# A change to a kernel

A Trainium2 kernel in raw Bass. Each change is traced through the code before it is run; then its result is given, and at the end why.

## The inputs

From the reference program:

~~~python
kernel_name = 'mk_metaformer_d4_conv_nchw256_r4_406051'
~~~

The reference program's inputs, by name, type and shape:

~~~text
x: float32 [8, 64, 16, 16]
L0_conv_Wq: float32 [64, 64]
L0_conv_bq: float32 [64]
L0_conv_Wk: float32 [64, 64]
L0_conv_bk: float32 [64]
L0_conv_Wv: float32 [128, 64]
L0_conv_bv: float32 [128]
L0_conv_Wf: float32 [64, 64]
L0_conv_bf: float32 [64]
L0_conv_bn_gamma: float32 [64]
L0_conv_bn_beta: float32 [64]
L0_conv_bn_mean: float32 [64]
L0_conv_bn_var: float32 [64]
L0_ffn_router_w: float32 [8, 64]
L0_ffn_w1: float32 [8, 64, 64]
L0_ffn_b1: float32 [8, 64]
L0_ffn_w2: float32 [8, 64, 64]
L0_ffn_b2: float32 [8, 64]
L1_conv_qkv_w: float32 [192, 64]
L1_conv_qkv_b: float32 [192]
L1_conv_fc_w: float32 [4, 4]
L1_conv_fc_b: float32 [4]
L1_conv_ln_g: float32 [16]
L1_conv_ln_b: float32 [16]
L1_conv_proj_w: float32 [64, 64]
L1_conv_proj_b: float32 [64]
L1_ffn_gate_w: float32 [64, 16]
L1_ffn_gate_b: float32 [16]
L1_ffn_w1: float32 [16, 64, 128]
L1_ffn_w2: float32 [16, 64, 128]
L1_ffn_w3: float32 [16, 128, 64]
L2_conv_phi_w: float32 [24, 256]
L2_conv_phi_b: float32 [24]
L2_conv_rms_w: float32 [256]
L2_conv_alpha_pre: float32 [1]
L2_conv_alpha_post: float32 [1]
L2_conv_alpha_res: float32 [1]
L2_conv_conv_w: float32 [64, 64, 3, 3]
L2_conv_conv_b: float32 [64]
L2_ffn_router_w: float32 [8, 64]
L2_ffn_w1: float32 [8, 64, 64]
L2_ffn_b1: float32 [8, 64]
L2_ffn_w2: float32 [8, 64, 64]
L2_ffn_b2: float32 [8, 64]
L3_conv_codebook: float32 [256, 64]
L3_ffn_gate_w: float32 [64, 8]
L3_ffn_gate_b: float32 [8]
L3_ffn_W1: float32 [8, 64, 128]
L3_ffn_b1: float32 [8, 128]
L3_ffn_W2: float32 [8, 128, 64]
L3_ffn_b2: float32 [8, 64]
~~~

## The kernel

This version passes the check below. Parts that the changes do not touch are left out, as marked.

~~~python
import concourse.bass as bass
from concourse import mybir
from contextlib import ExitStack
B, C, H, W = 8, 64, 16, 16
P = 128
NT = B * H * W // P
HALF = NT // 2
NPIX = H * W
DILS = (1, 2, 4, 8)
PADX = 8
CODES = 256
EPS_C, EPS_T = 1e-6, 1e-5
# ... lines 13 to 16 left out
PACKS = {
    "x": [("xT", P, NT * C)],
    "c0": [("wqkv", P, 256), ("bqkv", P, 256), ("ident", P, P), ("headmask", P, 128),
           ("headmean", P, P), ("blockmask", P, 16), ("wf", P, 64), ("bf", P, 64), ("bng", P, 64), ("bnb", P, 64),
           ("bnm", P, 64), ("bnv", P, 64)],
    "c1": [("xR", P, NT * C)],
    "r": [("rw0", P, 8), ("rw1", P, 16), ("rw2", P, 8), ("rw3", P, 8), ("gb1", P, 16), ("gb3", P, 8),
          ("b1_0", P, 4), ("b1_2", P, 4), ("b1_3", P, 8), ("b2_0", 16, 64), ("b2_2", 16, 64), ("b2_3", 16, 64),
          ("rank8", P, 8), ("rank16", P, 16)],
# ... lines 26 to 32 stand in the diff
    "m2": [("w1_2", P, 512)],
    "m3": [("w1_3", P, 1024), ("w2_3", P, 512)],
}
STAGED = ("m0", "m1", "m2", "m3")
WSCALE = 64.0
CSCALE = 16.0
SPREAD = [0, 2]
DIRECT = [1, 3]
SPLIT = [("r", "rw0"), ("m0", "w1_0"), ("r", "rw1"), ("m1", "w1_1"),
         ("m1", "wu_1"), ("m1", "w2_1"), ("l2", "convw"), ("r", "rw2"), ("m2", "w1_2"), ("l2", "cbT"),
         ("r", "rw3"), ("m3", "w1_3"), ("m3", "w2_3")]
SPLIT_COLS = 512
PACK_OF = {name: pk for pk, name in SPLIT}
HIGHS = ["w1_1", "wu_1", "w2_1", "w1_3", "rw0", "w1_0", "rw1", "rw2", "w1_2", "rw3", "w2_3",
         "convw", "cbT"]
POOL_LOWS = ["convw", "cbT"]
# ... lines 49 to 54 left out
def pack_columns(spec):
    at, where = 0, {}
    for name, rows, cols in spec:
        where[name] = (at, rows, cols)
        at += cols
    return where, at
def metaformer(nc: bass.Bass, dram, codebook, out):
    fp32, fp16, i32, u32 = mybir.dt.float32, mybir.dt.float16, mybir.dt.int32, mybir.dt.uint32
# ... lines 63 to 66 left out
    with ctx:
        def sb(name, shape, dt=fp32):
            return ctx.enter_context(nc.sbuf_tensor(name, shape, dt))
        def sem(name):
            return ctx.enter_context(nc.semaphore(name))
        packs, K = {}, {}
        kvx_mem = sb("kvx_mem", [P, 3 * (NT + 2 * PADX) * 2 * C])
        staged_at = NT * 256
        for pk, spec in PACKS.items():
            where, width = pack_columns(spec)
            if pk in STAGED:
                packs[pk] = kvx_mem[:, staged_at:staged_at + width]
                staged_at += width
            else:
                packs[pk] = sb("pack_" + pk, [P, width])[:, :]
            for name, (at, rows, cols) in where.items():
                K[name] = packs[pk][0:rows, at:at + cols]
        where, width = pack_columns(HALF_PACK)
        packs["half"] = sb("pack_half", [P, width], fp16)[:, :]
        for name, (at, rows, cols) in where.items():
            K[name] = packs["half"][0:rows, at:at + cols]
        at, _, cols = where["sel0"]
        K["sel0_rows"] = packs["half"][0:P, at:at + cols]
        WH, WL = {}, {}
# ... lines 91 to 94 left out
        both = sb("both", [P, 2, NT, C])
        res = both[:, 0, :, :]
        base = sb("base", [P, NT, C])
        xn = sb("xn", [P, NT, C])
# ... lines 99 to 107 left out
        qkv = kvx_mem[:, 0:NT * 256].rearrange("p (t c) -> p t c", c=256)
        big = sb("big", [P, 2 * 2304])
# ... lines 110 to 119 left out
        eg = big[:, 2048:3072].rearrange("p (j n) -> p j n", j=4)
        qkg = big[:, 3072:4096].rearrange("p (j n) -> p j n", j=4)
# ... lines 122 to 125 left out
        q1 = sb("q1", [P, NT, C])
# ... lines 127 to 141 left out
        fq = qC[:, :, :].rearrange("p i (t c) -> p (i t) c", c=C)
        stack = kvx_mem[:, 0:3 * NT * P // 2].bitcast(fp16).rearrange("p (r x t) -> p r x t", r=3, t=P)
# ... lines 144 to 153 left out
        sc = sb("sc", [P, 8])
        cbs = sb("cbs", [P, 64])
        cb2 = big[:, 1024:1024 + CODES]
        code_norm = sb("code_norm", [1, 2, CODES], fp16)
        minus = sb("minus", [1, P], fp16)
        nd = kvx_mem[:, 0:NT * CODES].rearrange("p (a c) -> p a c", a=NT)
# ... lines 160 to 166 stand in the diff
        o1 = sb("o1", [P, NT, 16])
        o2 = sb("o2", [P, NT, 16])
        rm = [sb(f"rm{i}", [P, NT]) for i in range(6)]
        c2 = sb("c2", [P, NT, 32], fp16)
        cT = sb("cT", [P, NT * P], fp16)
        b2s = sb("b2s", [P, 2, 64], fp16)
        DEPTH = 8
        HIGH_LAG, LAG, PLAIN_LAG = 2, 5, 3
        ring = DEPTH * 512
        g = kvx_mem[:, 0:ring].rearrange("p (a c) -> p a c", a=DEPTH)
        gw = kvx_mem[:, ring:2 * ring].rearrange("p (a c) -> p a c", a=DEPTH)
        gh = kvx_mem[:, 2 * ring:5 * ring // 2].bitcast(fp16).rearrange("p (a c) -> p a c", a=DEPTH)
        gl = kvx_mem[:, 5 * ring // 2:3 * ring].bitcast(fp16).rearrange("p (a c) -> p a c", a=DEPTH)
        acc_out = big[:, 0:512].rearrange("p (a n) -> p a n", a=2)
# ... lines 181 to 187 stand in the diff
            "norm_begun kvn_out heads_ready gate_out gmax_ready gexp_ready gated wf_in wf_out "
            "logits_out sub_ready exp_ready comb_ready comb_T comb_act comb_vec b2_ready "
            "h_out act_out cb_out weighted out_added pair_weighed pair_folded routed b2_both acc_copied acc_T skip_added unit_high unit_low_vec unit_low_pool second_out acc_in "
# ... lines 191 to 197 stand in the diff
        TRN = [x for x in SPL if x != "ln4"]
        units = [m["E"] * m["D2"] // P for m in MOE]
        first_unit = [chunks * sum(units[:m]) for m in range(4)]
        def spreads(m):
            return chunks * sum(units[a] for a in SPREAD if a < m)
        def added_before(m):
# ... lines 204 to 209 left out
        AFTER_MOE = ("ln2", "ln4", "ln6")
# ... lines 211 to 213 left out
        slots = [big[:, 768 * n:768 * n + 768] for n in range(6)] + \
                [pool_prod[:, 768 * n:768 * n + 768] for n in range(3)]
        logit_slots = slots[0:8] + [slots[8]] * 4
        PITCH = (NT + PADX) * C
        queries = kvx_mem[:, 0:NT * C].rearrange("p (x c) -> p x c", c=C)
        def rows3(r, a, x):
            at = PITCH * (1 + 2 * (1, 0, 2).index(r) + a) + C * x
            return kvx_mem[:, at:at + NT * C].rearrange("p (x c) -> p x c", c=C)
        def planes(first, count, tiles, c0, c1):
            plane = first[:, 0:tiles, c0:c1]
            (part, parts), tile, one = plane.ap
            return bass.AP(plane.tensor, plane.offset, [[part, parts], [PITCH, count], tile, one])
        def taps(r, i, a, c0, c1):
            first = rows3(r, a, -DILS[i])[:, :, c0:c1]
            (part, parts), (tile, tiles), (one, cols) = first.ap
            return bass.AP(first.tensor, first.offset,
                           [[part, parts], [DILS[i] * tile, 3], [tile, tiles], [one, cols]])
        @block.sync
# ... lines 232 to 237 stand in the diff
                sp.dma_start(out[:, t, :], res[:, t, :]).then_inc(S["stored"], 16)
            sp.wait_ge(S["stored"], 16 * chunks)
        @block.gpsimd
        def _(pool):
            def scale_weights(names):
                for name in names:
                    pool.wait_ge(loaded[PACK_OF[name]], 16)
# ... lines 245 to 247 left out
            def weight_lows(names):
                for name in names:
# ... lines 250 to 252 left out
                    for at in range(0, cols, SPLIT_COLS):
                        part = slice(at, min(at + SPLIT_COLS, cols))
                        last = nc.gpsimd.tensor_tensor(WL[name][:, part], K[name][:, part], WH[name][:, part],
                                                       ALU.subtract)
# ... lines 257 to 269 left out
            pool.wait_ge(loaded["c0"], 16)
            nc.gpsimd.tensor_tensor(center[:, :], center[:, :], K["ident"], ALU.add).then_inc(S["center_set"], 1)
            nc.gpsimd.tensor_scalar(negid, K["ident"], -1 / WSCALE, 1.0, ALU.mult, ALU.mult)\
# ... lines 273 to 275 left out
            def unit_lows(m):
                for k in range(chunks * units[m]):
                    if low_on_pool(m, k):
                        n = first_unit[m] + k
                        pool.wait_ge(S["unit_high"], added_before(m) + k + 1)
                        nc.gpsimd.tensor_tensor(gl[:, n % DEPTH, :], gw[:, n % DEPTH, :], gh[:, n % DEPTH, :],
                                                ALU.subtract).then_inc(S["unit_low_pool"], 1)
            def plain_lows():
                pool.wait_ge(S["routed"], 1)
                for k in range(chunks * units[3]):
                    if low_on_pool(3, k):
                        n = first_unit[3] + k
                        pool.wait_ge(S["unit_high"], added_before(3) + k + 1)
                        nc.gpsimd.tensor_tensor(gl[:, n % DEPTH, :], g[:, n % DEPTH, :], gh[:, n % DEPTH, :],
                                                ALU.subtract).then_inc(S["unit_low_pool"], 1)
            pool.wait_ge(S["b2_ready"], 1)
            scale_weights(["convw", "cbT"])
            weight_lows(["convw", "cbT"])
# ... lines 294 to 299 left out
            nc.gpsimd.tensor_tensor(cb2, K["cbT"], K["cbT"], ALU.mult).then_inc(S["cb_sq"], 1)
            pool.wait_ge(S["post_ready"], 1)
            nc.gpsimd.tensor_tensor(base[:, :, :], res[:, :, :],
                                    cbs[:, :].unsqueeze(1).broadcast_to([P, NT, C]), ALU.add)\
                .then_inc(S["bias_added"], 1)
            pool.wait_ge(S["bias_added"], 1)
# ... lines 306 to 316 stand in the diff
            for pk in ("c0", "half", "c1", "m0", "l1", "m2", "w2"):
                act.dma_start(packs[pk], dram[pk]).then_inc(loaded[pk], 16)
            def high(name, c, src=xn):
                act.wait_ge(S["src_ready"], chunks * SPL.index(name) + c + 1)
                nc.scalar.activation(xt[:, 4 * c:4 * c + 4, 0, :], src[:, 4 * c:4 * c + 4, :], ACT.Copy)\
                    .then_inc(S["high_ready"], 1)
            def split(name, between=None):
                src = {"stk": stk, "fln": fx}.get(name, xn)
                for c in range(2 if name in AFTER_MOE else 0, chunks):
                    high(name, c, src)
                if between:
                    between()
                if name in TRN:
                    act.wait_ge(S["halves_T"], 2 * TRN.index(name) + 1)
                    nc.scalar.activation(xs[:, 0:1024], bank[6][:, :].bitcast(fp16), ACT.Copy)\
                        .then_inc(S["chan_act"], 1)
            def copy_out(m, c):
# ... lines 334 to 337 left out
                nc.scalar.activation(acc_out[:, c % 2, :], bank[6 + c % 2][:, 0:256], ACT.Copy)\
                    .then_inc(S["acc_copied"], 1)
            def channels_in(half, where):
                act.wait_ge(S["res_T"], half + 1)
                nc.scalar.activation(x_channels[:, 512 * half:512 * half + 512], bank[where][:, :], ACT.Copy)\
# ... lines 343 to 346 left out
            def moe(m):
                cfg = MOE[m]
                E = cfg["E"]
# ... lines 350 to 354 left out
                if m in SPREAD:
                    act.wait_ge(S["comb_T"], 2 * SPREAD.index(m) + 1)
                    nc.scalar.activation(cT[0:2 * E, 0:1024], bank[4][0:2 * E, :].bitcast(fp16), ACT.Copy)\
# ... lines 358 to 406 left out
            def weight_high(name):
                act.wait_ge(loaded[PACK_OF[name]], 16)
                nc.scalar.activation(WH[name], K[name], ACT.Copy, scale=WSCALE).then_inc(S["weight_high"], 1)
# ... lines 410 to 421 left out
            nc.scalar.activation(x_channels[:, 0:512], bank[6][:, :], ACT.Copy).then_inc(S["x_chan"], 1)
            act.wait_ge(S["centred"], 1)
            nc.scalar.activation(wc[:, :], bank[5][:, 0:256], ACT.Copy).then_inc(S["wc_in"], 1)
            act.wait_ge(S["x_T"], 2)
            nc.scalar.activation(x_channels[:, 512:1024], bank[7][:, :], ACT.Copy).then_inc(S["x_chan"], 1)
# ... lines 427 to 450 left out
            nc.scalar.activation(K["qkvw"], bank[0][:, 0:192], ACT.Copy).then_inc(S["wq_in"], 1)
            low_pieces_in(8, 12)
            split("ln1")
            act.wait_ge(loaded["r"], 16)
# ... lines 455 to 458 left out
            for n, (i, r) in enumerate(SHIFTS):
                act.wait_ge(S["shift_out"], n + 1)
                nc.scalar.activation(planes(rows3(r, 0, 0), 2, NT, 16 * i, 16 * i + 16),
                                     bank[4 + n % 4][:, :].rearrange("p (a x c) -> p a x c", a=2, c=16),
                                     ACT.Copy).then_inc(S["shift_in"], 1)
# ... lines 464 to 467 left out
            split("stk")
# ... lines 469 to 472 left out
            split("fln")
            split("ln3")
            moe(1)
            load_table(ACT.Exp)
            split("ln4")
            for x in range(NT):
                if x == 8:
                    act.wait_ge(S["cz_ready"], 1)
                    nc.scalar.activation(hx[:, 8:24], co[:, 8:24], ACT.Exp).then_inc(S["ce_ready"], 1)
                    nc.scalar.activation(hx[:, 0:8], co[:, 0:8], ACT.Exp, scale=-1.0).then_inc(S["ce_ready"], 1)
                act.wait_ge(S["stack_T"], x + 1)
                nc.scalar.activation(stack[:, :, x, :], bank[2 + x % 4][:, 0:3 * P].rearrange("p (r t) -> p r t", r=3),
                                     ACT.Copy).then_inc(S["stack_act"], 1)
            act.wait_ge(S["post_ready"], 1)
            for h in range(2):
                act.wait_ge(S["conv_out"], h + 1)
                nc.scalar.activation(fx[:, 8 * h:8 * h + 8, :], bank[h][:, :].rearrange("p (x c) -> p x c", c=C),
                                     ACT.Copy, scale=sc[:, 5:6]).then_inc(S["conv_scaled"], 1)
            split("ln5")
            moe(2)
            def squares(h):
                nc.scalar.activation(fq[:, 8 * h:8 * h + 8, :], xn[:, 8 * h:8 * h + 8, :], ACT.Square)\
                    .then_inc(S["z_squared"], 1)
            squares(0)
            load_table(ACT.Exp)
            split("ln6", between=lambda: squares(1))
            for x in range(NT):
                act.wait_ge(S["zz_ready"], x // 8 + 1)
                act.wait_ge(S["dot_out"], x // 2 + 1)
# ... lines 502 to 507 stand in the diff
        def _(dve):
            V = nc.vector
            steps = [0]
            def seq(ins):
                steps[0] += 1
                ins.then_inc(S["vec_step"], 1)
                dve.wait_ge(S["vec_step"], steps[0])
            def bc(ap, n):
                return ap.unsqueeze(len(ap.shape)).broadcast_to(list(ap.shape) + [n])
            def row(ap, n):
                return ap.unsqueeze(1).broadcast_to([ap.shape[0], n] + list(ap.shape[1:]))
# ... lines 519 to 532 left out
            def low(name, c, src=xn):
                t = slice(4 * c, 4 * c + 4)
                dve.wait_ge(S["high_ready"], chunks * SPL.index(name) + c + 1)
                V.tensor_tensor(xt[:, t, 1, :], src[:, t, :], xt[:, t, 0, :], ALU.subtract)\
                    .then_inc(S["low_ready"], 1)
            def split(name):
                src = {"stk": stk, "fln": fx}.get(name, xn)
                for c in range(2 if name in AFTER_MOE else 0, chunks):
                    low(name, c, src)
                if name in TRN:
                    dve.wait_ge(S["halves_T"], 2 * TRN.index(name) + 2)
                    V.tensor_copy(xs[:, 1024:2048], bank[7][:, :].bitcast(fp16)).then_inc(S["chan_vec"], 1)
# ... lines 545 to 553 left out
            def moments(x0, x1, eps):
                st, t = bst[:, x0:x1, :], slice(x0, x1)
                V.tensor_tensor(mean[:, t], st[:, :, 1], st[:, :, 4], ALU.add)
                V.tensor_tensor(gap[:, t], st[:, :, 1], st[:, :, 4], ALU.subtract)
# ... lines 558 to 567 left out
            def early_norm(step):
# ... lines 569 to 606 left out
                else:
                    x = slice(4 * (step - 22), 4 * (step - 22) + 4)
                    V.tensor_tensor(xn[:, x, :], xn[:, x, :], bc(rstd[:, x], C), ALU.mult).then_inc(S["src_ready"], 1)
# ... lines 610 to 612 left out
            def code_distance(h):
                t = slice(8 * h, 8 * h + 8)
                dve.wait_ge(S["z_squared"], h + 1)
                seq(V.tensor_reduce(zz[:, t], fq[:, t, :], AX, ALU.add))
                V.tensor_scalar_mul(zz[:, t], zz[:, t], -1.0).then_inc(S["zz_ready"], 1)
# ... lines 618 to 630 left out
            def routing(m):
                cfg = MOE[m]
                E = cfg["E"]
# ... lines 634 to 647 left out
                for h, ((L, _, _, _, _), d) in enumerate(zip(A, D)):
                    dve.wait_ge(S["vec_step"], steps[0] - 1 + h)
                    V.tensor_tensor(L, L, bc(d[0], E), ALU.subtract).then_inc(S["sub_ready"], 1)
# ... lines 651 to 723 left out
            def turned_units(m):
# ... lines 725 to 733 left out
                def add_skip(c):
                    t = slice(4 * c, 4 * c + 4)
                    V.tensor_tensor(res[:, t, :], res[:, t, :], xn[:, t, :], ALU.add).then_inc(S["skip_added"], 1)
# ... lines 737 to 870 left out
            def plain_units(m):
                N, n0 = chunks * units[m], first_unit[m]
                for k in range(N + PLAIN_LAG):
                    if k < N and not low_on_pool(m, k):
                        n = n0 + k
                        dve.wait_ge(S["unit_high"], added_before(m) + k + 1)
                        V.tensor_tensor(gl[:, n % DEPTH, :], g[:, n % DEPTH, :], gh[:, n % DEPTH, :],
                                        ALU.subtract).then_inc(S["unit_low_vec"], 1)
                    if k >= PLAIN_LAG:
                        add_output(m, k - PLAIN_LAG)
            def mix_weights():
                dve.wait_ge(loaded["l1"], 16)
# ... lines 883 to 886 left out
                    last = V.tensor_tensor(mix[q, :], mix[q, :], K["ident"][q, 64 * h:64 * h + 64], ALU.add)
# ... lines 888 to 900 left out
            def phi_sums():
                dve.wait_ge(loaded["l2"], 16)
# ... lines 903 to 905 left out
            dve.wait_ge(loaded["x"], 16)
# ... lines 907 to 913 left out
            dve.wait_ge(loaded["c0"], 16)
# ... lines 915 to 975 left out
            dve.wait_ge(loaded["c1"], 16)
# ... lines 977 to 986 left out
            dve.wait_ge(loaded["r"], 16)
# ... lines 988 to 1027 left out
            for r in range(3):
                V.tensor_tensor(lg[:, :, r, :].rearrange("p a (s x) -> p a s x", s=3),
                                bank[r][:, 0:384].rearrange("p (a s x) -> p a s x", a=8, s=3),
                                lm[:, :].rearrange("p (a x) -> p a x", a=8).unsqueeze(2).broadcast_to([P, 8, 3, 16]),
                                ALU.subtract).then_inc(S["att_sub"], 1)
# ... lines 1033 to 1108 left out
            V.tensor_reduce(xsum[:, :], xn[:, :, :].rearrange("p x c -> p c x"), AX, ALU.add).then_inc(S["xsum_ready"], 1)
# ... lines 1110 to 1116 left out
            dve.wait_ge(S["norm_out"], 1)
            seq(V.tensor_scalar_mul(code_norm[:, 0, :], bank[1][0:1, 0:CODES], WSCALE ** -2))
            V.scalar_tensor_tensor(code_norm[:, 1, :], bank[1][0:1, 0:CODES], WSCALE ** -2, code_norm[:, 0, :],
                                   ALU.mult, ALU.subtract).then_inc(S["norm_set"], 1)
# ... lines 1121 to 1123 left out
            dve.wait_ge(S["ce_ready"], 2)
            M = hx[:, 8:24].rearrange("p (a b) -> p a b", b=4)
            MT = hx[:, 8:24].rearrange("p (a b) -> p b a", b=4)
            for step in range(40):
# ... lines 1128 to 1139 left out
                elif step == 5:
                    V.tensor_scalar_mul(cbs[:, :], K["convb"], sc[:, 3:4]).then_inc(S["post_ready"], 1)
# ... lines 1142 to 1146 left out
            dve.wait_ge(S["conv_added"], 1)
            seq(V.scalar_tensor_tensor(res[:, :, :], xn[:, :, :], sc[:, 4:5], base[:, :, :], ALU.mult, ALU.add))
# ... lines 1149 to 1151 left out
            for n in range(HALF):
                if n == 1:
                    code_distance(1)
                for x in (2 * n, 2 * n + 1):
                    dve.wait_ge(S["nd_ready"], x + 1)
                    V.max(mx8[:, x, :], nd[:, x, :]).then_inc(S["max_ready"], 1)
                for x in (2 * n, 2 * n + 1):
                    dve.wait_ge(S["max_ready"], x + 1)
# ... lines 1160 to 1167 stand in the diff
            rsqrt(rstd[:, 0:NT], veps[:, 0:NT], NT)
            normed(res, 0, NT)
            dve.wait_ge(S["src_ready"], chunks * SPL.index("ln7") + chunks)
            split("ln7")
            moe(3)
        @block.tensor
        def _(pe):
            T = nc.tensor
            ident = K["ident"]
            def transposed(name):
                for j in range(2):
                    if name in AFTER_MOE:
                        pe.wait_ge(S["acc_in"], chunks * SPREAD.index(AFTER_MOE.index(name)) + 3 + j)
                    for x in range(8):
                        if x % 4 == 0:
                            pe.wait_ge(S["low_ready"], chunks * SPL.index(name) + 2 * j + x // 4 + 1)
                        mm = T.transpose(bank[6 + j][:, :].bitcast(fp16)[:, P * x:P * x + P],
                                         xt[:, 8 * j + x, :, :].rearrange("p a c -> p (a c)"), K["identh"])
                    mm.then_inc(S["halves_T"], 1)
            def chan_ready(name):
                pe.wait_ge(S["chan_act"], TRN.index(name) + 1)
                pe.wait_ge(S["chan_vec"], TRN.index(name) + 1)
# ... lines 1190 to 1192 left out
            def keep_warm(n, unused=7):
                for _ in range(n):
                    T.matmul(bank[unused][:, :], xs[:, 0:P], xs[:, 0:512], start=True, stop=True)
            def warm_for_norm(s, n):
                pe.wait_ge(S["norm_begun"], s + 1)
                keep_warm(n, unused=2)
# ... lines 1199 to 1205 left out
            def residual_transposed(half, where):
                for i in range(4):
# ... lines 1208 to 1213 left out
                    mm = T.transpose(bank[where][:, P * i:P * i + P], res[:, t:t + 2, :], ident)
                mm.then_inc(S["res_T"], 1)
            def project_raw(n):
# ... lines 1217 to 1222 left out
                for h in range(2):
                    q = slice(64 * h, 64 * h + 64)
                    mm = T.matmul(bank[2 * (n % 3) + h][:, 0:192], x_channels[q, P * n:P * n + P], K["qkvw"][q, :],
                                  start=True, stop=True)
                mm.then_inc(S["kv1_out"], 1)
            def moe(m):
                cfg = MOE[m]
                E, U = cfg["E"], units[m]
# ... lines 1231 to 1235 left out
                def first(k):
# ... lines 1237 to 1247 left out
                    for name, dst in names:
                        T.matmul(dst[:, :], WH[name][:, P * un:P * un + P], x, start=True, stop=False)
                        mm = T.matmul(dst[:, :], WL[name][:, P * un:P * un + P], x, start=False, stop=True)
                    mm.then_inc(S["h_out"], 1)
# ... lines 1252 to 1257 left out
                def second(k):
                    n, c, un = n0 + k, k // U, k % U
                    out_bank, at = (bank[4 + k // 2 % 4], 256 * (k % 2)) if m == 1 else (bank[4 + k % 4], 0)
# ... lines 1261 to 1269 left out
                    for part, a in ((gh, 0), (gl, 1)):
# ... lines 1271 to 1273 left out
                        for t in range(4):
                            for b, w in ((0, WH), (1, WL)):
                                mm = T.matmul(out_bank[:, at + 64 * t:at + 64 * t + 64],
# ... lines 1277 to 1281 left out
                    mm.then_inc(S["second_out"], 1)
                def tile_pairs(ap):
                    return ap.rearrange("p (u h k) -> p h u k", h=2, k=P)
                def turned_second(k):
# ... lines 1286 to 1296 left out
                    for h in range(2):
                        mm = T.matmul(acc[64 * h:64 * h + 64, 0:256], K[f"w2_{m}"][:, 64 * un:64 * un + 64],
                                      tile_pairs(gw[:, n % DEPTH, :])[:, h], start=False, stop=(un == U - 1),
                                      skip_group_check=True)
                    mm.then_inc(S["second_out"], 1)
                def turn_back(c):
                    done = SPREAD.index(m) * chunks + c
                    pe.wait_ge(S["acc_copied"], done + 1)
                    for u in range(2):
                        mm = T.transpose(bank[6 + c % 2][:, 256 + P * u:256 + P * u + P],
                                         acc_out[:, c % 2, P * u:P * u + P], ident)
                    mm.then_inc(S["acc_T"], 1)
# ... lines 1309 to 1311 left out
                else:
                    split_weights(f"w1_{m}")
                    pe.wait_ge(loaded["w2"], 16)
                for x in range(NT):
                    mm = project(bank[5][:, E * x:E * x + E], x, f"rw{m}")
                mm.then_inc(S["logits_out"], 1)
# ... lines 1318 to 1320 left out
                if m in SPREAD:
                    for j in range(2):
                        pe.wait_ge(S["comb_ready"], 2 * SPREAD.index(m) + j + 1)
                        for x in range(8):
                            mm = T.transpose(bank[4 + j][0:2 * E, :].bitcast(fp16)[:, P * x:P * x + P],
                                             c2[:, 8 * j + x, 0:2 * E], K["identh"])
                        mm.then_inc(S["comb_T"], 1)
# ... lines 1328 to 1375 left out
            pe.wait_ge(loaded["c0"], 16)
            pe.wait_ge(loaded["x"], 16)
            for j in range(2):
                for i in range(4):
                    mm = T.transpose(bank[6 + j][:, P * i:P * i + P],
                                     K["xT"][:, P * (4 * j + i):P * (4 * j + i) + P], ident)
                mm.then_inc(S["x_T"], 1)
# ... lines 1383 to 1386 left out
            def whole_weights(n):
                name, piece, where = LOW_PIECES[n]
                pe.wait_ge(loaded[PACK_OF[name]], 16)
# ... lines 1390 to 1398 left out
            for n in range(8):
# ... lines 1400 to 1403 left out
                for h in range(2):
                    q = slice(64 * h, 64 * h + 64)
                    mm = T.matmul(bank[2 * (n % 3) + h][:, 0:256], x_channels[q, P * n:P * n + P], wc[q, :],
                                  start=True, stop=True)
                mm.then_inc(S["qkv_out"], 1)
            pe.wait_ge(loaded["half"], 16)
# ... lines 1410 to 1416 left out
            for j in range(4):
                if j % 2 == 0:
                    pe.wait_ge(S["qk_normed"], j // 2 + 1)
                for e in range(2):
                    for h in range(2):
                        tt = 2 * (2 * j + e) + h
                        for a in range(2):
                            q = slice(64 * h + 32 * a, 64 * h + 32 * a + 32)
                            mm = T.matmul(bank[4][q, 64 * j:64 * j + 64], qkv[:, tt, 64 + 32 * a:96 + 32 * a],
                                          qkv[:, tt, 128 + 64 * a:192 + 64 * a], start=(j == 0 and e == 0),
                                          stop=(j == 3 and e == 1), skip_group_check=True)
            mm.then_inc(S["kv_out"], 1)
            pe.wait_ge(S["weight_low_act"], 4)
            for i in range(HALF):
                if i % 4 == 0:
                    pe.wait_ge(S["qk_normed"], 3 + i // 4)
                mm = T.transpose(bank[6 + i // 4][:, P * (i % 4):P * (i % 4) + P],
                                 q1[:, 2 * i:2 * i + 2, :], ident)
                if i % 4 == 3:
                    mm.then_inc(S["q_T"], 1)
# ... lines 1437 to 1440 left out
            for n, (bd, b0) in enumerate(((bdg, 2), (bdc, 0))):
# ... lines 1442 to 1444 left out
                for j in range(4):
                    mm = T.matmul(bank[b0 + j // 2][:, 256 * (j % 2):256 * (j % 2) + 256], bd[:, j, :, :].rearrange("p a c -> p (a c)"),
                                  qC[:, 2 * j:2 * j + 2, :], start=True, stop=True)
                    if j % 2 == 1:
                        mm.then_inc(S["gate_out"], 1)
# ... lines 1450 to 1456 left out
            for j in range(2):
                for x in range(8):
                    for h in range(2):
                        q = slice(64 * h, 64 * h + 64)
                        mm = T.matmul(bank[2 + j][q, 64 * x:64 * x + 64],
                                      qkg[q, :, :].rearrange("p j (y x) -> p (j y) x", x=W)[:, :, 8 * j + x],
                                      wfs[q, :], start=False, stop=True, skip_group_check=True)
                mm.then_inc(S["wf_out"], 1)
            pe.wait_ge(loaded["l1"], 16)
# ... lines 1466 to 1482 left out
            for n, (i, r) in enumerate(SHIFTS):
                if n >= 4:
                    pe.wait_ge(S["shift_in"], n - 3)
                at = P * (2 * i + r // 2)
# ... lines 1487 to 1489 left out
            for n, r in enumerate(SUMMED_BY_TENSOR):
# ... lines 1491 to 1493 left out
                for c in range(8):
                    for e, part in enumerate(parts):
                        mm = T.matmul(bank[r][:, width * e:width * e + width], ident,
                                      part.rearrange("p (a c q) -> p a c q", c=8, q=48)[:, :, c, :],
                                      start=(c == 0 and e == 0), stop=(c == 7), skip_group_check=True)
                mm.then_inc(S["logit_summed"], 1)
            keep_warm(17, unused=3)
            for m in range(11):
                pe.wait_ge(S["value_product"], m + 1)
                for s in range(3):
                    mm = T.matmul(bank[2 + m // 3][:, 0:256], ident, slots[m % 9][:, 256 * s:256 * s + 256],
                                  start=(m % 3 == 0 and s == 0), stop=((m % 3 == 2 or m == 10) and s == 2))
                mm.then_inc(S["tap_row_summed"], 1)
            for name, weight, done in (("stk", "mix", "mix_out"), ("fln", "projs", "proj_out")):
                if name == "stk":
                    keep_warm(6, unused=6)
                else:
                    pe.wait_ge(S["fsq_ready"], 1)
                    keep_warm(12, unused=2)
                transposed(name)
                chan_ready(name)
                for x in range(NT):
                    mm = project(bank[x // 8][:, 64 * (x % 8):64 * (x % 8) + 64], x, weight)
                mm.then_inc(S[done], 1)
# ... lines 1518 to 1522 left out
            for x in range(NT):
# ... lines 1524 to 1527 left out
                if x == 1:
                    pe.wait_ge(S["cb_sq"], 1)
                    T.matmul(bank[1][0:1, 0:CODES], K["first64"], cb2, start=True, stop=True)\
                        .then_inc(S["norm_out"], 1)
# ... lines 1532 to 1541 left out
            split_weights("convw")
            pe.wait_ge(S["norm_set"], 1)
            for h in range(2):
                T.matmul(bank[h][:, :], zrow[:, 0:P], zrow[:, :], start=True, stop=False, skip_group_check=True)
            for x in range(NT):
                pe.wait_ge(S["stack_act"], x + 1)
                for x0, x1 in ((max(x - 1, 0), min(x + 2, 8)), (max(x - 1, 8), min(x + 2, NT))):
# ... lines 1549 to 1551 left out
                    for r in range(3):
                        for w in (WH, WL):
                            taps = w["convw"][:, 192 * r + 64 * (x0 - x + 1):192 * r + 64 * (x1 - x + 1)]
                            mm = T.matmul(dst, stack[:, r, x, :], taps, start=False, stop=(x == NT - 1),
                                          skip_group_check=True)
                if x in (8, NT - 1):
                    mm.then_inc(S["conv_out"], 1)
            warm_for_norm(5, 18)
            transposed("ln5")
            moe(2)
            warm_for_norm(6, 14)
            transposed("ln6")
# ... lines 1564 to 1569 stand in the diff
                for x in (2 * n, 2 * n + 1):
                    dst = bank[n % 4][:, 256 * (x % 2):256 * (x % 2) + 256]
                    for a in range(2):
                        T.matmul(dst, minus[:, :], code_norm[:, a, :], start=(a == 0), stop=False)
# ... lines 1574 to 1579 stand in the diff
def kernel(**inputs):
    import numpy as np
    import concourse.bacc as bacc
    from concourse.bass_utils import run_bass_kernel_spmd
    v = {k: np.asarray(a) for k, a in inputs.items()}
    two = lambda a: np.concatenate([a, a], axis=0)
    every = lambda a: np.broadcast_to(a, (P,) + a.shape)
    x = v["x"]
    parts = {"ident": np.eye(P, dtype=np.float32)}
    parts["xT"] = x.reshape(2, 4, C, 2, P).transpose(4, 1, 3, 0, 2).reshape(P, NT * C)
    parts["xR"] = x.transpose(0, 2, 3, 1).reshape(P, NT * C)
    parts["wqkv"] = two(np.concatenate([v["L0_conv_Wq"].T, v["L0_conv_Wk"].T, v["L0_conv_Wv"].T], axis=1))
    parts["bqkv"] = every(np.concatenate([v["L0_conv_bq"], v["L0_conv_bk"], v["L0_conv_bv"]]))
    head = np.arange(64) // 8
    parts["headmask"] = two((head[:, None] == np.arange(128)[None, :] // 16).astype(np.float32))
    parts["headmean"] = (np.arange(P)[:, None] // 8 == np.arange(P)[None, :] // 8).astype(np.float32) / np.float32(8)
    parts["wf"] = two(v["L0_conv_Wf"].T)
    for name, src in (("bf", "bf"), ("bng", "bn_gamma"), ("bnb", "bn_beta"), ("bnm", "bn_mean"), ("bnv", "bn_var")):
        parts[name] = every(v["L0_conv_" + src])
    parts["rank8"] = every(np.arange(8, 0, -1, dtype=np.float32))
    parts["rank16"] = every(np.arange(16, 0, -1, dtype=np.float32))
# ... lines 1601 to 1606 left out
    parts["rw1"], parts["gb1"] = two(v["L1_ffn_gate_w"]), every(v["L1_ffn_gate_b"])
# ... lines 1608 to 1610 left out
    parts["rw3"], parts["gb3"] = two(v["L3_ffn_gate_w"]), every(v["L3_ffn_gate_b"])
# ... lines 1612 to 1615 left out
    parts["qkvw"], parts["qkvb"] = two(v["L1_conv_qkv_w"].T), every(v["L1_conv_qkv_b"])
    b, y = np.arange(P) // H, np.arange(P) % H
    shift = [(b[:, None] == b[None, :]) & (y[:, None] == y[None, :] + r * d) for d in DILS for r in (-1, 1)]
    parts["shift"] = np.stack(shift, axis=1).astype(np.float32).reshape(P, 8 * P)
    parts["fcrep"] = two(np.repeat(v["L1_conv_fc_w"].T, 16, axis=0))
    parts["fcb"] = every(np.repeat(v["L1_conv_fc_b"], 16))
    ch = np.arange(64) % 16
    parts["fcmask"] = two((ch[:, None] == ch[None, :]).astype(np.float32))
# ... lines 1624 to 1629 stand in the diff
    parts["phib"] = every(v["L2_conv_phi_b"])
    parts["alpha"] = every(np.concatenate([np.repeat(v["L2_conv_alpha_" + n], k)
                                           for n, k in (("pre", 4), ("post", 4), ("res", 16))]))
    parts["convw"] = two(v["L2_conv_conv_w"].transpose(1, 2, 3, 0)[:, :, ::-1, :].reshape(64, 576))
    parts["convb"] = every(v["L2_conv_conv_b"])
    parts["cbT"] = two(v["L3_conv_codebook"].T)
    parts["first64"] = (np.arange(P) < 64).astype(np.float32)[:, None]
    parts["blockmask"] = (np.arange(P)[:, None] // 8 == np.arange(16)[None, :]).astype(np.float32)
    parts["identh"] = np.eye(P)
    parts["rowshift"] = np.concatenate([(b[:, None] == b[None, :]) & (y[:, None] == y[None, :] + r)
                                        for r in (-1, 0, 1)], axis=1)
    for name, E, per, size in (("sel0", 8, 2, 1.0), ("sel3", 8, 1, 1.0)):
        expert = np.arange(E // per * P) // (P // per)
        parts[name] = (np.tile(np.arange(E), 2)[:, None] == expert[None, :]) * size
    def pack(spec, dtype):
        where, width = pack_columns(spec)
        a = np.zeros((P, width), dtype)
        for name, (at, rows, cols) in where.items():
            a[0:rows, at:at + cols] = parts[name].astype(dtype) if dtype != np.float32 else parts[name]
# ... lines 1649 to 1651 left out
    for pk, spec in PACKS.items():
        arrays["in_" + pk] = pack(spec, np.float32)
    arrays["in_half"] = pack(HALF_PACK, np.float16)
    arrays["in_codebook"] = np.ascontiguousarray(v["L3_conv_codebook"])
    for name, a in arrays.items():
        dram[name[3:]] = nc.dram_tensor(name, a.shape, mybir.dt.from_np(a.dtype), kind="ExternalInput").ap()
    codebook = dram.pop("codebook")
    out = nc.dram_tensor("out_tokens", (P, NT, C), mybir.dt.float32, kind="ExternalOutput").ap()
    metaformer(nc, dram, codebook, out)
    r = run_bass_kernel_spmd(nc, [arrays], core_ids=[0])
    tokens = r.results[0]["out_tokens"]
    return tokens.reshape(B, H, W, C).transpose(0, 3, 1, 2)
~~~

## The check

Each version is built for the chip and then run in the instruction-level simulator with its race detector on. The run must end, and the outputs must be finite and agree with the reference within bounds. A version can fail by a data race, a semaphore race, a deadlock, NaN or inf, wrong values, a read of memory that it has not written, or a refusal by the build. The simulator fills memory that was never written with NaN and refuses most reads of bytes that still belong to an earlier tile.

## Change 1, to the kernel above

~~~diff
--- before.py
+++ after.py
@@ -26,7 +26,8 @@
     "l1": [("qkvw", P, 192), ("qkvb", P, 192), ("shift", P, 8 * P), ("fcrep", P, 4), ("fcb", P, 64), ("fcmask", P, 64),
            ("lng", P, 1), ("lnb", P, P), ("projw", P, 64), ("projb", P, 64)],
     "l2": [("samebatch", P, P), ("phi", 64, 96), ("rms", 64, 4), ("phib", P, 24), ("alpha", P, 24),
-           ("convw", P, 576), ("convb", P, 64), ("cbT", P, CODES), ("first64", P, 1)],
+           ("convw", P, 576), ("convb", P, 64), ("cbT", P, CODES), ("first64", P, 1),
+           ("codes", P, CODES)],
     "w2": [("w2_0", P, 256), ("w2_2", P, 256)],
     "m0": [("w1_0", P, 512)],
     "m1": [("w1_1", P, 2048), ("wu_1", P, 2048), ("w2_1", P, 1024)],
@@ -160,7 +161,11 @@
         mx8 = sb("mx8", [P, NT, 8])
         ix8 = sb("ix8", [P, NT, 8], u32)
         zz = sb("zz", [P, NT])
-        zq = kvx_mem[:, NT * CODES:NT * (CODES + C)].rearrange("p (t c) -> p t c", c=C)
+        zq = kvx_mem[:, 2 * NT * CODES:2 * NT * CODES + NT * C].rearrange("p (t c) -> p t c", c=C)
+        chosen = kvx_mem[:, NT * CODES:2 * NT * CODES].rearrange("p (a c) -> p a c", a=NT)
+        picked = big[:, 1280:1280 + 4 * 512].rearrange("p (a c) -> p a c", a=4)
+        index = sb("index", [P, NT])
+        book = sb("book", [P, 2, C])
         rl = sb("rl", [P, NT, 16])
         rp = sb("rp", [P, NT, 16])
         rk = sb("rk", [P, NT, 16])
@@ -181,7 +186,7 @@
         b2low = sb("b2low", [16, 65])
         b2both = sb("b2both", [16, 64], fp16)
         bank = [ctx.enter_context(nc.psum_tensor(f"bank{i}", [P, 512], fp32)) for i in range(8)]
-        loaded = {pk: sem("loaded_" + pk) for pk in packs}
+        loaded = {pk: sem("loaded_" + pk) for pk in list(packs) + ["book"]}
         S = {n: sem(n) for n in (
             "vec_step src_ready high_ready low_ready halves_T chan_act chan_vec weight_scaled weight_high weight_low_pool weight_low_vec weight_low_act low_difference "
             "consts_set ones_set negid_set mask4_set center_set centred wc_in x_T x_chan wq_centred wq_in res_T res_chan qkv_out qkv_in sq_ready qk_normed q_T q_chan kv_out kv_sq "
@@ -191,7 +196,7 @@
             "logit_product logit_summed value_product tap_row_summed kv1_out kv1_in shift_out shift_in att_sub att_exp mix_set mix_out pb_out pbias_in "
             "cent_ready fsq_ready proj_out "
             "pads_set stack_T stack_act xsum_ready pool_out phis_ready poolT_in co_out cz_ready "
-            "ce_ready post_ready bias_added conv_out conv_scaled conv_added cb_sq norm_out norm_set z_squared zz_ready dot_out nd_ready max_ready idx_ready gathered0 gathered1 gathered2 gathered3 stored").split()}
+            "ce_ready post_ready bias_added conv_out conv_scaled conv_added cb_sq norm_out norm_set z_squared zz_ready dot_out nd_ready max_ready idx_ready index_in code_chosen choice_T choice_in code_out stored").split()}
         block = ctx.enter_context(nc.Block())
         chunks = 4
         SPL = ["ln1", "stk", "fln", "ln3", "ln4", "ln5", "ln6", "ln7"]
@@ -232,6 +237,8 @@
         def _(sp):
             for pk in ("x", "r", "m1", "l2", "m3"):
                 sp.dma_start(packs[pk], dram[pk]).then_inc(loaded[pk], 16)
+            for a in range(2):
+                sp.dma_start(book[:, a, :], codebook[P * a:P * a + P, :]).then_inc(loaded["book"], 16)
             for c in range(chunks):
                 sp.wait_ge(S["out_added"], added_before(3) + units[3] * (c + 1))
                 t = slice(4 * c, 4 * c + 4)
@@ -306,11 +313,12 @@
             pool.wait_ge(S["conv_scaled"], 2)
             nc.gpsimd.tensor_tensor(base[:, :, :], base[:, :, :], fx[:, :, :], ALU.add).then_inc(S["conv_added"], 1)
             for x in range(NT):
-                pool.wait_ge(S["idx_ready"], x + 1)
-                nc.gpsimd.indirect_dma_start(
-                    out=zq[:, x, :], out_offset=None, in_=codebook,
-                    in_offset=bass.IndirectOffsetOnAxis(ap=ix8[:, x, 0:1], axis=0))\
-                    .then_inc(S[f"gathered{x // 4}"], 16)
+                pool.wait_ge(S["idx_ready"], x // 2 * 2 + 2)
+                if x % 2 == 0:
+                    nc.gpsimd.tensor_copy(index[:, x:x + 2], ix8[:, x:x + 2, 0]).then_inc(S["index_in"], 1)
+                pool.wait_ge(S["index_in"], x // 2 + 1)
+                nc.gpsimd.tensor_scalar(chosen[:, x, :], K["codes"], index[:, x:x + 1], 1.0, ALU.is_equal, ALU.mult)\
+                    .then_inc(S["code_chosen"], 1)
             plain_lows()
         @block.scalar
         def _(act):
@@ -502,6 +510,12 @@
                 nc.scalar.activation(nd[:, x, :], bank[x // 2 % 4][:, 256 * (x % 2):256 * (x % 2) + 256],
                                      ACT.Identity, scale=2.0 / WSCALE, bias=zz[:, x:x + 1])\
                     .then_inc(S["nd_ready"], 1)
+            for n in range(8):
+                act.wait_ge(S["choice_T"], n + 1)
+                if n >= 4:
+                    act.wait_ge(S["code_out"], n - 3)
+                nc.scalar.activation(picked[:, n % 4, :], bank[4 + n % 2][:, :], ACT.Copy)\
+                    .then_inc(S["choice_in"], 1)
             split("ln7")
             moe(3)
         @block.vector
@@ -1160,8 +1174,9 @@
                     V.max_index(ix8[:, x, :], mx8[:, x, :], nd[:, x, :]).then_inc(S["idx_ready"], 1)
             for c in range(chunks):
                 t = slice(4 * c, 4 * c + 4)
-                dve.wait_ge(S[f"gathered{c}"], 16 * 4)
-                seq(V.tensor_tensor(zq[:, t, :], zq[:, t, :], xn[:, t, :], ALU.subtract))
+                dve.wait_ge(S["code_out"], 2 * c + 2)
+                seq(V.tensor_tensor(zq[:, t, :], bank[(6, 7, 1, 3)[c]][:, 0:256]
+                                    .rearrange("p (t c) -> p t c", c=C), xn[:, t, :], ALU.subtract))
                 seq(V.tensor_tensor(zq[:, t, :], zq[:, t, :], xn[:, t, :], ALU.add))
                 seq(V.tensor_tensor(res[:, t, :], res[:, t, :], zq[:, t, :], ALU.add))
                 stats(res, 4 * c, 4 * c + 4, EPS_T, signal=(c == 3))
@@ -1564,6 +1579,27 @@
             chan_ready("ln6")
             split_weights("cbT")
             pe.wait_ge(S["consts_set"], 4)
+            def turn_choice(n):
+                if n >= 2:
+                    pe.wait_ge(S["choice_in"], n - 1)
+                pe.wait_ge(S["code_chosen"], 2 * n + 2)
+                for x in (2 * n, 2 * n + 1):
+                    for a in range(2):
+                        at = 256 * (x % 2) + P * a
+                        mm = T.transpose(bank[4 + n % 2][:, at:at + P], chosen[:, x, P * a:P * a + P], ident)
+                mm.then_inc(S["choice_T"], 1)
+            def pick_codes(n):
+                pe.wait_ge(S["choice_in"], n + 1)
+                if n >= 4:
+                    pe.wait_ge(S["nd_ready"], 16)
+                for x in (2 * n, 2 * n + 1):
+                    for a in range(2):
+                        at = 256 * (x % 2) + P * a
+                        mm = T.matmul(bank[(6, 7, 1, 3)[x // 4]][:, 64 * (x % 4):64 * (x % 4) + 64],
+                                      picked[:, n % 4, at:at + P], book[:, a, :], start=(a == 0), stop=(a == 1))
+                mm.then_inc(S["code_out"], 1)
+            pe.wait_ge(loaded["book"], 32)
+            pe.wait_ge(S["chan_vec"], TRN.index("ln6") + 1)
             for n in range(8):
                 if n >= 4:
                     pe.wait_ge(S["nd_ready"], 2 * (n - 3))
@@ -1574,6 +1610,13 @@
                     for w in (WH, WL):
                         mm = T.matmul(dst, xs[:, P * x:P * x + P], w["cbT"], start=False, stop=(w is WL))
                 mm.then_inc(S["dot_out"], 1)
+            for n in range(9):
+                if n < 8:
+                    turn_choice(n)
+                if n >= 1:
+                    pick_codes(n - 1)
+                if n >= 4:
+                    keep_warm(4, unused=0)
             warm_for_norm(7, 16)
             transposed("ln7")
             moe(3)
@@ -1624,6 +1667,7 @@
     parts["lng"] = np.tile(v["L1_conv_ln_g"], 8)[:, None]
     parts["lnb"] = np.broadcast_to(np.tile(v["L1_conv_ln_b"], 8)[:, None], (P, P))
     parts["projw"], parts["projb"] = two(v["L1_conv_proj_w"].T), every(v["L1_conv_proj_b"])
+    parts["codes"] = every(np.arange(CODES, dtype=np.float32))
     parts["samebatch"] = (b[:, None] == b[None, :]).astype(np.float32)
     parts["phi"] = v["L2_conv_phi_w"].reshape(24, 4, 64).transpose(2, 0, 1).reshape(64, 96)
     parts["rms"] = v["L2_conv_rms_w"].reshape(4, 64).T
~~~

### Trace

1. The diff in order.
 - `l2` gains `("codes", P, CODES)`.
 - `zq` moves to kvx_mem columns 8192–9216. `chosen` takes 4096–8192 and `picked` takes big 1280–3328. `index` [P,16] and `book` [P,2,64] are new tensors.
 - `loaded` gains `book`. `gathered0..3` leave, and `index_in code_chosen choice_T choice_in code_out` arrive.
 - SP adds two codebook DMAs.
 - Pool replaces the gather with an index copy and a comparison.
 - ACT adds eight bank 4/5 copies into `picked`.
 - DVE reads banks 6, 7, 1, 3 instead of gathered rows.
 - PE adds `turn_choice`, `pick_codes`, two waits and a nine-trip loop with `keep_warm`.
 - The host fills `parts["codes"]`.

2. Host and packs. `codes` is 0..255 on every partition, shape [128,256], matching the spec. It follows the 1-column `first64`; any fp32 column starts on a 4-byte multiple. Growth is 1024 + 512 + 64 = 1600 bytes per partition. The whole total cannot be formed from the printed lines, and the growth is small.

3. kvx_mem has 3·32·128 = 12288 columns, so `zq` ending at 9216 fits. Does anything live sit under the new ranges? Staging is m0 4096–4608, m1 4608–9728, m2 9728–10240, m3 10240–11776. `chosen` and `zq` cover only m0 and part of m1, whose weights are read by the weight splits, before expert layer 0. The rings are g 0–4096, gw 4096–8192, gh 8192–10240, gl from 10240. Layer 2's ring readers finish before its output reaches `res`, from which ln6 and the distances derive; the first `chosen` write waits on `idx_ready`, downstream of that. `nd` occupies 0–4096, disjoint from `chosen`.

4. Does layer 3 reuse `gh` while `zq` is being read? The final `zq` read is `seq(V.tensor_tensor(res[:, t, :], res[:, t, :], zq[:, t, :], ALU.add))`, which waits for completion. ln7's normalisation, split, routing and first units follow from that `res`, so ACT's writes of `gh` are ordered later.

5. `picked` at big 1280–3328 starts exactly after `cb2` (1024–1280), and big has 4608 columns. `acc_out` ends at 512; `eg` and `qkg` belong to layer 0, the slots to layer 1. Lines 110–119 may name more views of big and are left out. No printed user of this range is live between ln6 and ln7.

6. Book: each DMA adds 16 to `loaded["book"]`, and PE waits for 32. Could one DMA's partial counts satisfy that? The total is 32, so both must complete in full. The destination `book[:, a, :]` is fresh, and 2·128 rows cover all 256 codes.

7. Pool, x=0: waits `idx_ready` ≥ 2, copies `ix8[:, 0:2, 0]` as u32 to fp32 `index[:, 0:2]`, then waits `index_in` ≥ 1. x=1: the waits are 2 and 1, already met. x=8: 10 and 5. x=15: 16 and 8. DVE increments `idx_ready` once per x, in order, so both indices of a pair exist. The copy and the comparison have a semaphore between them. Codes up to 255 convert exactly. The [P,1] fp32 scalar and SBUF operands suit GpSimd; no PSUM operand is present. `K["codes"]` needs `loaded["l2"]`: `scale_weights(["convw", "cbT"])` ran earlier on Pool with `pool.wait_ge(loaded[PACK_OF[name]], 16)`, and PACK_OF of both is l2. The row is written before use.

8. `turn_choice(0)` waits `code_chosen` ≥ 2 and transposes four fp32 128×128 blocks to bank 4; n=1 uses bank 5; n=2 waits `choice_in` ≥ 1, meaning bank 4 was copied; n=7 waits `choice_in` ≥ 6 and `code_chosen` ≥ 16. Bank 4+n%2 is therefore never overwritten while ACT reads it. `choice_T` is raised on the last transpose, and matmuls finish in program order as the Trainium skill's TensorE page states, so all four blocks are covered. Before this, banks 4 and 5 served layer 2's combine transposes, logits and `spread` matmuls, consumed before ln6.

9. ACT n=0: `choice_T` ≥ 1, copies to `picked` slot 0. n=4: also `code_out` ≥ 1, so pick 0 has read slot 0. n=7: `code_out` ≥ 4, pick 3 has read slot 3. Each slot holds until read.

10. `pick_codes(n)` waits `choice_in` ≥ n+1. Banks: n=0,1 → 6; 2,3 → 7; 4,5 → 1; 6,7 → 3. Banks 6 and 7 were last read by the ln6 split; `chan_ready("ln6")` waits for both `chan_act` and `chan_vec`. Banks 1 and 3 held dot products for n=5 and 7; `pe.wait_ge(S["nd_ready"], 16)` covers all ACT reads. Accumulation: for each x, a=0 starts and a=1 follows immediately in the same columns. Does the next x's start damage its neighbour? The PSUM page says `first_mm` clears bits, not data, and the earlier group is already complete. Sums stay intact.

11. Values: block a transposed gives [code, token]; the matmul contracts codes against `book[:, a, :]`, giving token by 64 channels. One entry of the 256 is 1, so the result is the selected codebook row. Column 64·(x%4) matches the DVE view of 0:256 as four tiles.

12. DVE chunk c waits `code_out` ≥ 2c+2: 2, 4, 6, 8 for banks 6, 7, 1, 3. Each bank is complete at its wait, and PE's later picks go elsewhere. The instruction has one PSUM input, within the rule. Later writes into banks 6 and 7 come from `transposed("ln7")`, which waits for `low_ready`, downstream of all four reads.

13. `keep_warm(4, unused=0)` starts at loop n=4. Bank 0's last useful contents are dots n=4, tokens x=8,9. `turn_choice(4)` has waited `code_chosen` ≥ 10, hence `idx_ready` 10, hence `nd_ready` 10, so ACT has finished with bank 0. Its reads of `xs` precede ln7's rewrite, which follows PE's `halves_T`. `warm_for_norm(7,16)` uses bank 2, covered by the `nd_ready` 16 wait in `pick_codes(4)`.

14. Deadlock? PE issues all eight dots first, and those need only `nd_ready` from ACT's existing loop. ACT finishes its 16 `nd` rows before waiting on `choice_T`. Then trip n=1 needs choices 2,3 and pick 0 needs copy 0; trip n=5 needs copies 3 and 4; copy 4 needs pick 0, already issued in trip 1. Trip 8 only picks 7. DVE finishes all `idx_ready` increments before waiting on `code_out`. No cycle forms.

15. Forecast: no fault found. The riskiest new access is `pick_codes(4)` overwriting bank 1 after ACT's `nd` reads; `pe.wait_ge(S["nd_ready"], 16)` closes it. Residual doubt rests on unprinted views of big and the space total. A pass is expected.

Verdict before the run: it passes the check (chance of passing: 86 in 100).

### Result

The version passed the check.

## Why change 1 passed

A near version failed with a data race:

~~~text
PsumBankConflict: PSUM bank conflict (core 0): DVE READ(bank6) and the earlier PE WRITE(bank6) both use PSUM bank 6, partitions 0-31, and nothing orders them: the earlier instruction is PE instruction #2409 and engine DVE is only synchronized with PE instructions through #2401.
Prior Instruction I-6605 :  PE Matmult out=[dt.float32@bank6_set+320:[[512, 128], [1, 64]]] in=[dt.float32@book_set+64:[[128, 128], [1, 64]], dt.float32@big_set+2688:[[4608, 128], [1, 128]]] start_tensor_calc=False stop_tensor_calc=True tile_size=(128, 128) tile_position=(0, 0)  update:S[code_out]++1
[cut]
~~~

From that version to this one:

~~~diff
--- before.py
+++ after.py
@@ -1176,5 +1176,5 @@
                 t = slice(4 * c, 4 * c + 4)
                 dve.wait_ge(S["code_out"], 2 * c + 2)
-                seq(V.tensor_tensor(zq[:, t, :], bank[6 + c // 2][:, 256 * (c % 2):256 * (c % 2) + 256]
+                seq(V.tensor_tensor(zq[:, t, :], bank[(6, 7, 1, 3)[c]][:, 0:256]
                                     .rearrange("p (t c) -> p t c", c=C), xn[:, t, :], ALU.subtract))
                 seq(V.tensor_tensor(zq[:, t, :], zq[:, t, :], xn[:, t, :], ALU.add))
@@ -1591,8 +1591,10 @@
             def pick_codes(n):
                 pe.wait_ge(S["choice_in"], n + 1)
+                if n >= 4:
+                    pe.wait_ge(S["nd_ready"], 16)
                 for x in (2 * n, 2 * n + 1):
                     for a in range(2):
                         at = 256 * (x % 2) + P * a
-                        mm = T.matmul(bank[6 + x // 8][:, 64 * (x % 8):64 * (x % 8) + 64],
+                        mm = T.matmul(bank[(6, 7, 1, 3)[x // 4]][:, 64 * (x % 4):64 * (x % 4) + 64],
                                       picked[:, n % 4, at:at + P], book[:, a, :], start=(a == 0), stop=(a == 1))
                 mm.then_inc(S["code_out"], 1)
~~~

The easiest place to break is where DVE reads picked codes while PE is still picking. DVE waits `dve.wait_ge(S["code_out"], 2 * c + 2)`, so at c=0 only picks 0 and 1 are known to be finished. PE does not wait for DVE before pick 2. The `bank[(6, 7, 1, 3)[x // 4]]` destinations put each chunk's four tokens in a bank of its own, so picks 2 and 3 write bank 7 while DVE reads bank 6.

In the near version `bank[6 + x // 8]` put tokens 0 to 7 in bank 6. The message names the write to `bank6_set+320`, which is x=5 in pick 2, unordered with the DVE read of bank 6. The columns differ, but the message's check, like the Trainium skill's PSUM page, works by bank and quadrant, not address.

Banks 1 and 3 still held dot products, and the move came with `pe.wait_ge(S["nd_ready"], 16)` before pick 4; all 16 of ACT's `nd` reads are then done. The wait is likely redundant: pick 4 also waits for `choice_in` ≥ 5, which ACT raises only after its `nd` loop in program order. Leaving out that wait alone was not run. By the PSUM page such an overlap on the chip raises `PSUM_COLLISION`; the simulator pass does not settle that for this version.

The trace in hindsight. The forecast was right. Step 12 decided it: the waits 2, 4, 6, 8 match banks 6, 7, 1, 3, and "PE's later picks go elsewhere" is the property that the near version lacked. Step 10 closed the reuse of banks 1 and 3. Step 15 ranked that reuse as riskiest, while the near run failed at the hazard of step 12; steps 10 and 15 also credit the `nd_ready` wait alone and miss that `choice_in` already follows ACT's `nd` reads.

Step 5 rested on left-out views of `big`, and step 2 left the space total unformed. The pass settles both for this build and simulator run.

To carry over. When PE keeps filling PSUM results that DVE drains in chunks under a count, check that the matmuls beyond the counted ones for which PE does not wait for DVE lie in other banks or quadrants, since disjoint columns of one bank and quadrant still conflict, and that the banks taken instead have been read out.
